# A change to a kernel

A Trainium2 kernel in Tile. Each change is traced through the code before it is run; then its result is given, and at the end why.

## The kernel

This version passes the check below.

~~~python
import math
from contextlib import ExitStack
import concourse.bass as bass
import concourse.tile as tile
from concourse import mybir
from concourse.masks import make_identity
from concourse._compat import with_exitstack
F32 = mybir.dt.float32
AF = mybir.ActivationFunctionType
ALU = mybir.AluOpType
AX = mybir.AxisListType
PSUM = bass.MemoryType.PSUM
P = 128
D = 512
NT = 256
T = NT // P
DC = D // P
H = 16
HD = D // H
Q = H // 4
JC = 512
SUB = JC // P
NPRE = 9
LN_EPS = 1e-5
SCALE = 1.0 / math.sqrt(HD)
(R_L0X_B, R_L0A_BV, R_L0A_BO, R_L1X_BV, R_L1X_BO, R_L1A_BV, R_L1A_BO, R_LN_G, R_LN_B) = range(9)
NROWS = 9
C_L0A_BQ, C_L0A_BK, C_L1X_BQ, C_L1X_BK, C_L1A_BQ, C_L1A_BK = range(6)
NCOLS = 6
@with_exitstack
def perceiver_kernel(
    ctx: ExitStack,
    tc: tile.TileContext,
    x_d, ctx_d, rows_d, cols_d, gate_rows_d,
    l0x_w_d, l0a_wqkv_d, l0a_wo_d, l0g_w_d, l0e_d,
    l1x_w_d, l1a_wqkv_d, l1a_wo_d, l1g_w_d, l1e_d, l1b1_d, l1b2_d,
    out_d,
):
    nc = tc.nc
    NCH = ctx_d.shape[0]
    NE0 = l0e_d.shape[0] - 1
    I0 = 384
    IC0 = I0 // P
    NE1, NHF = l1e_d.shape[0], l1e_d.shape[1]
    FH = l1b1_d.shape[2] // NHF * P
    FC = FH // P
    const = ctx.enter_context(tc.tile_pool(name="const", bufs=1))
    work = ctx.enter_context(tc.tile_pool(name="work", bufs=2))
    small = ctx.enter_context(tc.tile_pool(name="small", bufs=4))
    psum = ctx.enter_context(tc.tile_pool(name="psum", bufs=2, space=PSUM))
    def bank(tag, bufs, shape=None):
        return psum.tile(shape or [P, 512], F32, tag=tag, name=f"ps_{tag}", bufs=bufs)
    def ps_sc(shape=None):
        return bank("sc", 4, shape)
    def ps_mm(shape=None):
        return bank("sc", 4, shape)
    def ps_kv():
        return bank("kv", 2)
    def ps_ac(shape=None):
        return bank("ac", 2, shape)
    ctx_scope = ExitStack()
    kvp = ctx_scope.enter_context(tc.tile_pool(name="kvp", bufs=3, side="right"))
    dram = ctx_scope.enter_context(
        tc.tile_pool(name="dram", bufs=1, space=bass.MemoryType.DRAM)
    )
    early_scope = ExitStack()
    early = early_scope.enter_context(tc.tile_pool(name="early", bufs=2, side="right"))
    x = const.tile([P, T, D], F32, name="x")
    nc.sync.dma_start(out=x, in_=x_d.rearrange("(t p) d -> p t d", p=P))
    rows = const.tile([P, NROWS, D], F32, name="rows")
    nc.gpsimd.dma_start(out=rows, in_=rows_d.partition_broadcast(P))
    grow = const.tile([P, NE0 + NE1], F32, name="grow")
    nc.gpsimd.dma_start(out=grow, in_=gate_rows_d.partition_broadcast(P))
    cols = const.tile([P, NCOLS, DC], F32, name="cols")
    nc.gpsimd.dma_start(out=cols, in_=cols_d)
    l0g_w = const.tile([P, DC, NE0], F32, name="l0g_w")
    nc.gpsimd.dma_start(out=l0g_w, in_=l0g_w_d)
    l1g_w = const.tile([P, DC, NE1], F32, name="l1g_w")
    nc.gpsimd.dma_start(out=l1g_w, in_=l1g_w_d)
    l1b1 = const.tile([P, NE1, NHF * FC], F32, name="l1b1")
    nc.gpsimd.dma_start(out=l1b1, in_=l1b1_d)
    l1b2 = const.tile([NE1, D], F32, name="l1b2")
    nc.gpsimd.dma_start(out=l1b2, in_=l1b2_d)
    ident = const.tile([P, P], F32, name="ident")
    make_identity(nc, ident)
    eps = const.tile([P, 1], F32, name="eps")
    nc.vector.memset(eps, LN_EPS)
    tri = const.tile([P, NE0, NE0], F32, name="tri")
    nc.gpsimd.memset(tri, 1.0)
    nc.gpsimd.affine_select(
        out=tri, in_=tri, compare_op=ALU.is_ge, fill=0.0, base=-1,
        pattern=[[1, NE0], [-1, NE0]], channel_multiplier=0,
    )
    band = const.tile([P, 2 * P], F32, name="band")
    nc.gpsimd.memset(band, 0.0)
    nc.gpsimd.affine_select(
        out=band, in_=band, compare_op=ALU.is_ge, fill=-1e30, base=-1,
        pattern=[[1, 2 * P]], channel_multiplier=-1,
    )
    nc.gpsimd.affine_select(
        out=band, in_=band, compare_op=ALU.is_ge, fill=-1e30, base=P,
        pattern=[[-1, 2 * P]], channel_multiplier=1,
    )
    halves = const.tile([P, P], F32, name="halves")
    nc.gpsimd.memset(halves, 0.0)
    nc.gpsimd.memset(halves[0:64, 64:128], -9e15)
    nc.gpsimd.memset(halves[64:128, 0:64], -9e15)
    class InOrder:
        def __lshift__(self, ins):
            tc.keep_in_program_order(ins)
    queue = InOrder()
    def norm_stats(src):
        st = small.tile([P, 6], F32, tag="bn_st", name="bn_st")
        nc.vector.bn_stats(out=st, in_=src)
        mv = small.tile([P, 2], F32, tag="bn_mv", name="bn_mv")
        nc.vector.bn_aggr(out=mv, in_=st)
        sd = small.tile([P, 1], F32, tag="bn_sd", name="bn_sd")
        nc.scalar.activation(sd, mv[:, 1:2], AF.Sqrt, bias=eps)
        rs = small.tile([P, 1], F32, tag="bn_rs", name="bn_rs")
        nc.vector.reciprocal(rs, sd)
        return mv[:, 0:1], rs
    def norm_T(roll=0, fill=None):
        xT = work.tile([P, DC, NT], F32, tag="xT", name="xT", bufs=1)
        for t in range(T):
            mean, rs = norm_stats(x[:, t, :])
            xn = work.tile([P, D], F32, tag="xn", name="xn")
            nc.vector.tensor_scalar(xn, x[:, t, :], mean, rs, ALU.subtract, ALU.mult)
            if t == 0 and fill:
                fill(2)
            tp = ps_mm([P, DC, P])
            for dc in range(DC):
                queue << nc.tensor.transpose(tp[:, dc, :], xn[:, dc * P : (dc + 1) * P], ident)
            at = (t * P - roll) % NT
            first = min(P, NT - at)
            nc.vector.tensor_copy(xT[:, :, at : at + first], tp[:, :, :first])
            if first < P:
                nc.vector.tensor_copy(xT[:, :, : P - first], tp[:, :, first:])
        return xT
    def add_rows(t, ps, row):
        tmp = work.tile([P, D], F32, tag="tmp", name="tmp")
        nc.vector.tensor_add(tmp, ps, rows[:, row, :])
        nc.vector.tensor_add(x[:, t, :], x[:, t, :], tmp)
    def feature_major(res, w, f0, xT, col, scale=None):
        for fc in range(DC):
            ps = ps_mm([P, NT])
            for dc in range(DC):
                queue << nc.tensor.matmul(
                    ps, w[:, dc, f0 + fc * P : f0 + (fc + 1) * P], xT[:, dc, :],
                    start=dc == 0, stop=dc == DC - 1,
                )
            b = cols[:, col, fc : fc + 1]
            if scale is None:
                nc.vector.tensor_scalar(res[:, fc, :], ps, b, None, ALU.add)
            else:
                nc.vector.tensor_scalar(res[:, fc, :], ps, b, scale, ALU.add, ALU.mult)
    def project_out(oT, w, row):
        for t in range(T):
            ps = ps_mm()
            for dc in range(DC):
                queue << nc.tensor.matmul(
                    ps, oT[:, dc, t * P : (t + 1) * P], w[:, dc, :],
                    start=dc == 0, stop=dc == DC - 1,
                )
            add_rows(t, ps, row)
    def self_attention(xT, wo, col_q, row_v, row_o, blocks, load_qkv, roll=0, fill=None):
        fill = fill or (lambda n: None)
        with tc.tile_pool(name="sa", bufs=1) as sa:
            v = sa.tile([P, T, D], F32, name="v_sa")
            oT = sa.tile([P, DC, NT], F32, name="oT")
            qT = sa.tile([P, DC, NT], F32, name="qT_sa")
            kT = sa.tile([P, DC, NT], F32, name="kT_sa")
            with tc.tile_pool(name="saw", bufs=1) as saw:
                wqkv = load_qkv(saw)
                xT = xT()
                feature_major(qT, wqkv, 0, xT, col_q)
                feature_major(kT, wqkv, D, xT, col_q + 1)
                for t in range(T):
                    ps = ps_mm()
                    for dc in range(DC):
                        queue << nc.tensor.matmul(
                            ps, xT[:, dc, t * P : (t + 1) * P], wqkv[:, dc, 2 * D : 3 * D],
                            start=dc == 0, stop=dc == DC - 1,
                        )
                    nc.vector.tensor_add(v[:, t, :], ps, rows[:, row_v, :])
            with tc.tile_pool(name="sas", bufs=2) as sas:
                attention_blocks(sas, qT, kT, v, oT, blocks, roll, fill)
            fill(1)
            project_out(oT, wo, row_o)
    def attention_blocks(sas, qT, kT, v, oT, blocks, roll, fill):
        def weights(t, qp):
            keys, mask = blocks[t]
            k0, nk = keys[0] * P, len(keys) * P
            mask_b = mask.unsqueeze(1).to_broadcast([P, 2, nk])
            sc = [ps_sc([P, 2, 256]) for _ in range(4)]
            for i in range(2):
                for r in range(4):
                    part = slice(32 * r, 32 * r + 32)
                    queue << nc.tensor.matmul(
                        sc[r][:, i, :nk],
                        qT[part, 2 * qp + i, t * P : (t + 1) * P],
                        kT[part, 2 * qp + i, k0 : k0 + nk],
                        start=True, stop=True,
                    )
            e = sas.tile([P, 4, 2, nk], F32, tag="e_sa", name="e_sa", padded_shape=[P, 4, 2, 256])
            nm = small.tile([P, 4, 2], F32, tag="nm_sa", name="nm_sa")
            sm = small.tile([P, 4, 2], F32, tag="sm_sa", name="sm_sa")
            for r in range(4):
                s = sas.tile([P, 2, nk], F32, tag="s_sa", name="s_sa", padded_shape=[P, 2, 256])
                nc.vector.scalar_tensor_tensor(
                    s, sc[r][:, :, :nk], SCALE, mask_b, ALU.mult, ALU.add
                )
                nc.vector.tensor_reduce(nm[:, r, :], s, AX.X, ALU.max, negate=True)
                for i in range(2):
                    nc.scalar.activation(
                        e[:, r, i, :], s[:, i, :], AF.Exp, bias=nm[:, r, i : i + 1],
                        accum_out=sm[:, r, i : i + 1],
                    )
            rc = small.tile([P, 4, 2], F32, tag="rc_sa", name="rc_sa")
            nc.vector.reciprocal(rc, sm)
            for r in range(4):
                nc.vector.tensor_mul(
                    e[:, r], e[:, r], rc[:, r].unsqueeze(2).to_broadcast([P, 2, nk])
                )
            return e
        def attend(t, qp, e):
            keys, _ = blocks[t]
            pT = sas.tile([P, 4, 2, 2, P], F32, tag="pT", name="pT", bufs=1)
            for r in range(4):
                tp = ps_ac([P, 2, 2, P])
                for i in range(2):
                    for kb in range(len(keys)):
                        queue << nc.tensor.transpose(tp[:, i, kb, :], e[:, r, i, kb * P : (kb + 1) * P], ident)
                nc.any.tensor_copy(pT[:, r, :, : len(keys), :], tp[:, :, : len(keys), :])
            av = ps_mm([P, 2, P])
            for i in range(2):
                for kb, kt in enumerate(keys):
                    for r in range(4):
                        h = 4 * (2 * qp + i) + r
                        queue << nc.tensor.matmul(
                            av[32 * r : 32 * r + 32, i, :],
                            v[:, kt, h * HD : (h + 1) * HD],
                            pT[:, r, i, kb, :],
                            start=kb == 0 and i == 0, stop=kb == len(keys) - 1,
                            skip_group_check=True,
                        )
            at = (t * P + roll) % NT
            first = min(P, NT - at)
            q2 = slice(2 * qp, 2 * qp + 2)
            nc.vector.tensor_copy(oT[:, q2, at : at + first], av[:, :, :first])
            if first < P:
                nc.vector.tensor_copy(oT[:, q2, : P - first], av[:, :, first:])
        pending = None
        for t in range(T):
            for qp in range(Q // 2):
                e = weights(t, qp)
                fill(2 if pending is None else 1)
                if pending is not None:
                    attend(*pending)
                pending = (t, qp, e)
        fill(1)
        attend(*pending)
    def top_k_mask(vals, n, k):
        other = vals.unsqueeze(1).to_broadcast([P, n, n])
        own = vals.unsqueeze(2).to_broadcast([P, n, n])
        gt = work.tile([P, n, n], F32, tag="tk_gt", name="tk_gt")
        nc.vector.tensor_tensor(gt, other, own, ALU.is_gt)
        eq = work.tile([P, n, n], F32, tag="tk_eq", name="tk_eq")
        nc.vector.tensor_tensor(eq, other, own, ALU.is_equal)
        nc.vector.tensor_mul(eq, eq, tri[:, :n, :n])
        nc.vector.tensor_add(gt, gt, eq)
        rank = small.tile([P, n], F32, tag="tk_rank", name="tk_rank")
        nc.vector.tensor_reduce(rank, gt, AX.X, ALU.add)
        mask = small.tile([P, n], F32, tag="tk_mask", name="tk_mask")
        nc.vector.tensor_scalar(mask, rank, float(k), None, ALU.is_lt)
        return mask
    def gate_logits(xT, t, w, n):
        ps = ps_mm([P, n])
        for dc in range(DC):
            queue << nc.tensor.matmul(
                ps, xT[:, dc, t * P : (t + 1) * P], w[:, dc, :],
                start=dc == 0, stop=dc == DC - 1,
            )
        return ps
    l1x_wkv = kvp.tile([P, 2, DC, D], F32, name="l1x_wkv", bufs=1)
    nc.sync.dma_start(out=l1x_wkv, in_=l1x_w_d[:, 1:3])
    w_key, w_value = l1x_wkv[:, 0], l1x_wkv[:, 1]
    def key_unit(ct, kT, fc):
        ps = ps_kv()
        for dc in range(DC):
            queue << nc.tensor.matmul(
                ps, w_key[:, dc, fc * P : (fc + 1) * P], ct[:, dc, :],
                start=dc == 0, stop=dc == DC - 1,
            )
            if dc == DC - 1:
                queue << nc.scalar.activation(
                    kT[:, fc, :], ps, AF.Identity, bias=cols[:, C_L1X_BK, fc : fc + 1]
                )
            yield
    def value_unit(ct, v, s):
        ps = ps_kv()
        for dc in range(DC):
            queue << nc.tensor.matmul(
                ps, ct[:, dc, s * P : (s + 1) * P], w_value[:, dc, :],
                start=dc == 0, stop=dc == DC - 1,
            )
            if dc == DC - 1:
                queue << nc.vector.tensor_add(v, ps, rows[:, R_L1X_BV, :])
            yield
    def run(unit):
        for _ in unit:
            pass
    csum = const.tile([P, DC, NCH], F32, name="csum")
    kv_d = [dram.tile([2, P, DC * JC], F32, name=f"kv{c}") for c in range(NPRE)]
    summed = set()
    def chunk_sum(c, ct):
        if c not in summed:
            summed.add(c)
            nc.vector.tensor_reduce(csum[:, :, c], ct, AX.X, ALU.add)
    def load_sum(c):
        ct = kvp.tile([P, DC, JC], F32, tag="ct", name="ct")
        nc.sync.dma_start(out=ct, in_=ctx_d[c])
        chunk_sum(c, ct)
    def early_load(c):
        ct = early.tile([P, DC, JC], F32, tag="ck", name="ck")
        nc.sync.dma_start(out=ct, in_=ctx_d[c])
        chunk_sum(c, ct)
        return ct
    def early_chunk(c, ct):
        kT = kvp.tile([P, DC, JC], F32, tag="kT", name="kT", bufs=2)
        for fc in range(DC):
            run(key_unit(ct, kT, fc))
            if fc == DC - 1:
                nc.gpsimd.dma_start(out=kv_d[c][0], in_=kT.rearrange("p c j -> p (c j)"))
            yield
        for s in range(SUB):
            v = kvp.tile([P, D], F32, tag="v", name="v", bufs=6)
            run(value_unit(ct, v, s))
            nc.gpsimd.dma_start(out=kv_d[c][1][:, s * D : (s + 1) * D], in_=v)
            yield
    FIRST = 7
    first = [early_load(0), early_load(1)]
    rest = list(range(FIRST, NCH))
    for c in range(FIRST):
        units = early_chunk(c, first[c])
        n = min(8, len(rest)) if c + 1 < FIRST else len(rest)
        for k in range(2 * SUB):
            for c2 in rest[n * k // 8 : n * (k + 1) // 8]:
                load_sum(c2)
            next(units, 0)
        for _ in units:
            pass
        rest = rest[n:]
        if c + 2 < FIRST:
            first.append(early_load(c + 2))
    def early_rest():
        for c in range(FIRST, NPRE):
            yield from early_chunk(c, early_load(c))
    unmade = early_rest()
    def early_fill(n):
        for _ in range(n):
            next(unmade, 0)
    l0a_scope = ExitStack()
    l0w = l0a_scope.enter_context(tc.tile_pool(name="l0w", bufs=1))
    l0a_wo = l0w.tile([P, DC, D], F32, name="l0a_wo")
    with tc.tile_pool(name="l0xw", bufs=1) as l0xw:
        l0x_w = l0xw.tile([P, 2 * DC, D], F32, name="l0x_w")
        nc.sync.dma_start(out=l0x_w, in_=l0x_w_d)
        nc.sync.dma_start(out=l0a_wo, in_=l0a_wo_d)
        cmean = const.tile([P, DC], F32, name="cmean")
        nc.vector.tensor_reduce(cmean, csum, AX.X, ALU.add)
        nc.vector.tensor_scalar(cmean, cmean, 1.0 / (NCH * JC), None, ALU.mult)
        cmean_b = const.tile([P, DC, P], F32, name="cmean_b")
        nc.vector.tensor_copy(cmean_b, cmean.unsqueeze(2).to_broadcast([P, DC, P]))
        xT = norm_T()
        pss = [ps_mm() for _ in range(T)]
        for k in range(2 * DC):
            for t in range(T):
                lhsT = xT[:, k, t * P : (t + 1) * P] if k < DC else cmean_b[:, k - DC, :]
                queue << nc.tensor.matmul(pss[t], lhsT, l0x_w[:, k, :], start=k == 0, stop=k == 2 * DC - 1)
        for t in range(T):
            add_rows(t, pss[t], R_L0X_B)
    def l0a_qkv(pool):
        w = pool.tile([P, DC, 3 * D], F32, name="l0a_wqkv")
        nc.sync.dma_start(out=w, in_=l0a_wqkv_d)
        return w
    self_attention(
        lambda: norm_T(fill=early_fill), l0a_wo, C_L0A_BQ, R_L0A_BV, R_L0A_BO,
        [([0], band[:, P:]), ([0, 1], band)], l0a_qkv, fill=early_fill,
    )
    l0a_scope.close()
    moe_scope = ExitStack()
    moe0 = moe_scope.enter_context(tc.tile_pool(name="moe0", bufs=2))
    xT = norm_T(fill=early_fill)
    early_fill(NPRE * 2 * SUB)
    comb = []
    for t in range(T):
        ps = gate_logits(xT, t, l0g_w, NE0)
        score = small.tile([P, NE0], F32, tag="score", name="score")
        nc.scalar.activation(score, ps, AF.Sigmoid)
        sb = small.tile([P, NE0], F32, tag="sb", name="sb")
        nc.vector.tensor_add(sb, score, grow[:, :NE0])
        g = sb.rearrange("p (g e) -> p g e", g=4)
        pair = small.tile([P, 4, 6], F32, tag="pair", name="pair")
        nc.vector.tensor_add(pair[:, :, 0:3], g[:, :, 0:3], g[:, :, 1:4])
        nc.vector.tensor_add(pair[:, :, 3:5], g[:, :, 0:2], g[:, :, 2:4])
        nc.vector.tensor_add(pair[:, :, 5:6], g[:, :, 0:1], g[:, :, 3:4])
        gs = small.tile([P, 4], F32, tag="gs", name="gs")
        nc.vector.tensor_reduce(gs, pair, AX.X, ALU.max)
        gm = top_k_mask(gs, 4, 2)
        low = small.tile([P, 4], F32, tag="low", name="low")
        nc.vector.tensor_scalar(low, gm, 1.0, 1e30, ALU.subtract, ALU.mult)
        m = small.tile([P, NE0], F32, tag="msk", name="msk")
        m3 = m.rearrange("p (g e) -> p g e", g=4)
        nc.vector.tensor_mul(m3, g, gm.unsqueeze(2).to_broadcast([P, 4, 4]))
        nc.vector.tensor_add(m3, m3, low.unsqueeze(2).to_broadcast([P, 4, 4]))
        sel = top_k_mask(m, NE0, 4)
        w = small.tile([P, NE0], F32, tag="w0", name="w0")
        nc.vector.tensor_mul(w, score, sel)
        den = small.tile([P, 1], F32, tag="den", name="den")
        nc.vector.tensor_reduce(den, w, AX.X, ALU.add)
        nc.vector.tensor_scalar(den, den, 1e-20, None, ALU.add)
        nc.vector.reciprocal(den, den)
        cb = const.tile([P, NE0], F32, name=f"comb{t}")
        nc.vector.tensor_scalar(cb, w, den, 2.5, ALU.mult, ALU.mult)
        comb.append(cb)
    def moe0_out(e, hT, wt):
        w2 = wt[:, 2 * DC * I0 :].rearrange("p (i h) -> p i h", h=D)
        for t in range(T):
            ps = ps_ac()
            for ic in range(IC0):
                queue << nc.tensor.matmul(
                    ps, hT[:, ic, t * P : (t + 1) * P], w2[:, ic, :],
                    start=ic == 0, stop=ic == IC0 - 1,
                )
            if e < NE0:
                nc.vector.scalar_tensor_tensor(
                    x[:, t, :], ps, comb[t][:, e : e + 1], x[:, t, :], ALU.mult, ALU.add
                )
            else:
                nc.vector.tensor_add(x[:, t, :], x[:, t, :], ps)
    pending = None
    for e in range(NE0 + 1):
        wt = moe0.tile([P, 2 * DC * I0 + IC0 * D], F32, tag="we0", name="we0", bufs=3)
        nc.sync.dma_start(out=wt, in_=l0e_d[e])
        w1 = wt[:, : DC * I0].rearrange("p (c i) -> p c i", c=DC)
        w3 = wt[:, DC * I0 : 2 * DC * I0].rearrange("p (c i) -> p c i", c=DC)
        hT = moe0.tile([P, IC0, NT], F32, tag="hT0", name="hT0")
        for ic in range(IC0):
            gu = ps_sc([P, 2, NT])
            for k, wk in enumerate((w1, w3)):
                for dc in range(DC):
                    queue << nc.tensor.matmul(
                        gu[:, k, :], wk[:, dc, ic * P : (ic + 1) * P], xT[:, dc, :],
                        start=dc == 0, stop=dc == DC - 1,
                    )
            sg = work.tile([P, NT], F32, tag="sg", name="sg")
            nc.scalar.activation(sg, gu[:, 0, :], AF.Silu)
            nc.vector.tensor_mul(hT[:, ic, :], sg, gu[:, 1, :])
        if pending is not None:
            moe0_out(*pending)
        pending = (e, hT, wt)
    moe0_out(*pending)
    moe_scope.close()
    early_scope.close()
    with tc.tile_pool(name="xa", bufs=2) as xa:
        l1x_wqo = xa.tile([P, 2, DC, D], F32, name="l1x_wqo", bufs=1)
        for k, i in enumerate((0, 3)):
            nc.sync.dma_start(out=l1x_wqo[:, k], in_=l1x_w_d[:, i])
        wo = l1x_wqo[:, 1]
        late = list(range(NPRE, NCH))
        sequence, n = [], 0
        for k in range(NCH):
            if n * NCH <= k * NPRE and n < NPRE:
                sequence.append(n)
                n += 1
            else:
                sequence.append(late[k - n])
        cts, kTs, vs_of = {}, {}, {}
        made = set()
        def load(c):
            cts[c] = kvp.tile([P, DC, JC], F32, tag="ct", name="ct")
            nc.sync.dma_start(out=cts[c], in_=ctx_d[c])
        def keys(k, fc):
            if k == len(late):
                return
            c = late[k]
            if fc == 0:
                kTs[c] = kvp.tile([P, DC, JC], F32, tag="kT", name="kT", bufs=2)
            yield from key_unit(cts[c], kTs[c], fc)
            made.add(("k", c, fc))
        def values(k, s):
            c = late[k]
            v = vs_of[c, s] = kvp.tile([P, D], F32, tag="v", name="v", bufs=6)
            yield from value_unit(cts[c], v, s)
            made.add(("v", c, s))
        def projections():
            load(late[0])
            for fc in range(DC):
                yield from keys(0, fc)
            for k in range(len(late)):
                if k + 1 < len(late):
                    load(late[k + 1])
                for s in range(SUB):
                    yield from values(k, s)
                    yield from keys(k + 1, s)
        stream = projections()
        total, done = len(late) * 2 * SUB * DC, 0
        def fill(upto):
            nonlocal done
            while done < upto and next(stream, 0) is None:
                done += 1
        def need(what):
            while what not in made:
                fill(done + 1)
        fill(DC * DC)
        qT = xa.tile([P, DC, NT], F32, name="qT", bufs=1)
        feature_major(qT, l1x_wqo[:, 0], 0, norm_T(), C_L1X_BQ, SCALE)
        acc = [ps_ac([P, 2, NT]) for _ in range(2)]
        def restore(c):
            kTs[c] = xa.tile([P, DC, JC], F32, tag="kTp", name="kTp", bufs=1)
            nc.sync.dma_start(out=kTs[c].rearrange("p c j -> p (c j)"), in_=kv_d[c][0])
            vp = xa.tile([P, SUB, D], F32, tag="vp", name="vp", bufs=1)
            nc.sync.dma_start(out=vp.rearrange("p s d -> p (s d)"), in_=kv_d[c][1])
            for s in range(SUB):
                vs_of[c, s] = vp[:, s, :]
        def scores(c, s, qp, e, nm, sm, then):
            sc = [ps_sc([P, 2, NT]) for _ in range(4)]
            for i in range(2):
                for r in range(4):
                    part = slice(32 * r, 32 * r + 32)
                    queue << nc.tensor.matmul(
                        sc[r][:, i, :],
                        kTs[c][part, 2 * qp + i, s * P : (s + 1) * P],
                        qT[part, 2 * qp + i, :],
                        start=True, stop=True,
                    )
            for r in range(4):
                queue << nc.vector.tensor_reduce(
                    nm[:, 2 * qp : 2 * qp + 2, r], sc[r], AX.X, ALU.max, negate=True
                )
                if r == 1:
                    then()
                for i in range(2):
                    q = 2 * qp + i
                    queue << nc.scalar.activation(
                        e[:, 4 * i + r, :], sc[r][:, i, :], AF.Exp,
                        bias=nm[:, q, r : r + 1], accum_out=sm[:, q, r : r + 1],
                    )
        def attend(first, last, qp, es, v):
            for i in range(2):
                for r in range(4):
                    h = 4 * (2 * qp + i) + r
                    queue << nc.tensor.matmul(
                        acc[qp][32 * r : 32 * r + 32, i, :],
                        v[:, h * HD : (h + 1) * HD], es[qp][:, 4 * i + r, :],
                        start=first and i == 0, stop=last, skip_group_check=True,
                    )
        def scaled(c, s, sm):
            rc = small.tile([P, H], F32, tag="rc", name="rc")
            queue << nc.vector.reciprocal(rc, sm.rearrange("p q r -> p (q r)"))
            vs = xa.tile([P, D], F32, tag="vs", name="vs", bufs=3)
            queue << nc.vector.tensor_mul(
                vs.rearrange("p (h d) -> p h d", h=H),
                vs_of[c, s].rearrange("p (h d) -> p h d", h=H),
                rc.unsqueeze(2).to_broadcast([P, H, HD]),
            )
            return vs
        halves_of = NCH * SUB * 2
        pending, n = None, 0
        for c in sequence:
            if c < NPRE:
                restore(c)
            for s in range(SUB):
                if c >= NPRE:
                    for fc in range(DC):
                        need(("k", c, fc))
                nm = small.tile([P, Q, 4], F32, tag="nm", name="nm")
                sm = small.tile([P, Q, 4], F32, tag="sm", name="sm")
                es = []
                for qp in range(2):
                    e = xa.tile([P, H // 2, NT], F32, tag="e", name="e", bufs=4)
                    es.append(e)
                    def then():
                        if qp == 0 and pending is not None:
                            pending[1][1] = scaled(*pending[2])
                    scores(c, s, qp, e, nm, sm, then)
                    n += 1
                    fill(-(-total * n // halves_of))
                    if qp == 1 and c >= NPRE:
                        need(("v", c, s))
                    if pending is not None:
                        attend(*pending[0], qp, *pending[1])
                pending = ((n == 2, n == halves_of), [es, None], (c, s, sm))
        pending[1][1] = scaled(*pending[2])
        for qp in range(2):
            attend(*pending[0], qp, *pending[1])
        oT = xa.tile([P, DC, NT], F32, tag="oT", name="oT", bufs=1)
        for qp in range(2):
            queue << nc.vector.tensor_copy(oT[:, 2 * qp : 2 * qp + 2, :], acc[qp])
        project_out(oT, wo, R_L1X_BO)
    ctx_scope.close()
    ffn_scope = ExitStack()
    ffn = ffn_scope.enter_context(tc.tile_pool(name="ffn", bufs=2, side="right"))
    with tc.tile_pool(name="l1a", bufs=1) as l1a:
        l1a_wo = l1a.tile([P, DC, D], F32, name="l1a_wo")
        nc.sync.dma_start(out=l1a_wo, in_=l1a_wo_d)
        def l1a_qkv(pool):
            w = pool.tile([P, DC, 3 * D], F32, name="l1a_wqkv")
            nc.sync.dma_start(out=w, in_=l1a_wqkv_d)
            return w
        self_attention(
            lambda: norm_T(roll=64), l1a_wo, C_L1A_BQ, R_L1A_BV, R_L1A_BO,
            [([0], halves), ([1], halves)], l1a_qkv, roll=64,
        )
    xT = norm_T()
    probs = []
    y = const.tile([P, T, D], F32, name="y")
    for t in range(T):
        ps = gate_logits(xT, t, l1g_w, NE1)
        lg = small.tile([P, NE1], F32, tag="lg", name="lg")
        nc.vector.tensor_add(lg, ps, grow[:, NE0:])
        nc.vector.tensor_scalar(lg, lg, 1.0 / 0.9, None, ALU.mult)
        keep = top_k_mask(lg, NE1, 2)
        nm = small.tile([P, 1], F32, tag="nm1", name="nm1")
        nc.vector.tensor_reduce(nm, lg, AX.X, ALU.max, negate=True)
        ex = small.tile([P, NE1], F32, tag="ex", name="ex")
        nc.scalar.activation(ex, lg, AF.Exp, bias=nm)
        nc.vector.tensor_mul(ex, ex, keep)
        sm = small.tile([P, 1], F32, tag="sm1", name="sm1")
        nc.vector.tensor_reduce(sm, ex, AX.X, ALU.add)
        nc.vector.reciprocal(sm, sm)
        pr = const.tile([P, NE1], F32, name=f"probs{t}")
        nc.vector.tensor_scalar(pr, ex, sm, None, ALU.mult)
        probs.append(pr)
        tp = ps_mm([NE1, P])
        queue << nc.tensor.transpose(tp, pr, ident)
        prT = small.tile([NE1, P], F32, tag="prT", name="prT")
        nc.vector.tensor_copy(prT, tp)
        ps = ps_mm()
        queue << nc.tensor.matmul(ps, prT, l1b2, start=True, stop=True)
        nc.vector.tensor_copy(y[:, t, :], ps)
    def ffn_out(e, hT, wt):
        w2 = wt[:, DC * FH :].rearrange("p (f h) -> p f h", h=D)
        for t in range(T):
            ps = ps_ac()
            for fc in range(FC):
                queue << nc.tensor.matmul(
                    ps, hT[:, fc, t * P : (t + 1) * P], w2[:, fc, :],
                    start=fc == 0, stop=fc == FC - 1,
                )
            nc.vector.scalar_tensor_tensor(
                y[:, t, :], ps, probs[t][:, e : e + 1], y[:, t, :], ALU.mult, ALU.add
            )
    pending = None
    for e in range(NE1):
        for hf in range(NHF):
            wt = ffn.tile([P, DC * FH + FC * D], F32, tag="we1", name="we1", bufs=4)
            nc.sync.dma_start(out=wt, in_=l1e_d[e, hf])
            w1 = wt[:, : DC * FH].rearrange("p (c f) -> p c f", c=DC)
            hT = ffn.tile([P, FC, NT], F32, tag="hT1", name="hT1")
            for fc in range(FC):
                ps = ps_sc([P, NT])
                for dc in range(DC):
                    queue << nc.tensor.matmul(
                        ps, w1[:, dc, fc * P : (fc + 1) * P], xT[:, dc, :],
                        start=dc == 0, stop=dc == DC - 1,
                    )
                b = hf * FC + fc
                nc.scalar.activation(hT[:, fc, :], ps, AF.Gelu, bias=l1b1[:, e, b : b + 1])
            if pending is not None:
                ffn_out(*pending)
            pending = (e, hT, wt)
    ffn_out(*pending)
    ffn_scope.close()
    out_v = out_d.rearrange("(t p) d -> p t d", p=P)
    for t in range(T):
        mean, rs = norm_stats(y[:, t, :])
        yn = work.tile([P, D], F32, tag="xn", name="yn")
        nc.vector.tensor_scalar(yn, y[:, t, :], mean, rs, ALU.subtract, ALU.mult)
        nc.vector.tensor_mul(yn, yn, rows[:, R_LN_G, :])
        add_rows(t, yn, R_LN_B)
        nc.sync.dma_start(out=out_v[:, t, :], in_=x[:, t, :])
def _by_partition(w):
    k, n = w.shape
    return w.reshape(k // P, P, n).transpose(1, 0, 2)
def _layout(i):
    import numpy as np
    a = {}
    a["x"] = i["x"].reshape(NT, D)
    a["ctx"] = i["ctx_1024"].reshape(-1, JC, DC, P).transpose(0, 3, 2, 1)
    wqkv1 = i["L1_attn_w_qkv"].reshape(D, H, 3, HD).transpose(0, 2, 1, 3).reshape(D, 3 * D)
    bqkv1 = i["L1_attn_b_qkv"].reshape(H, 3, HD).transpose(1, 0, 2).reshape(3 * D)
    bqkv0 = i["L0_attn_bqkv"]
    a["rows"] = np.stack([
        i["L0_xattn_b"], bqkv0[2 * D :], i["L0_attn_bo"], i["L1_xattn_bv"], i["L1_xattn_bo"],
        bqkv1[2 * D :], i["L1_attn_b_o"], i["L1_ffn_ln_g"], i["L1_ffn_ln_b"],
    ])
    a["cols"] = np.stack([
        bqkv0[:D], bqkv0[D : 2 * D], i["L1_xattn_bq"], i["L1_xattn_bk"], bqkv1[:D], bqkv1[D : 2 * D],
    ]).reshape(NCOLS, DC, P).transpose(2, 0, 1)
    a["gate_rows"] = np.concatenate([i["L0_ffn_gate_bias"], i["L1_ffn_gate_b"]])
    a["l0x_w"] = _by_partition(i["L0_xattn_W"].T)
    a["l0a_wqkv"] = _by_partition(i["L0_attn_Wqkv"].T)
    a["l0a_wo"] = _by_partition(i["L0_attn_Wo"].T)
    a["l0g_w"] = _by_partition(i["L0_ffn_gate_w"].T)
    def packed(parts):
        return np.concatenate([_by_partition(w).reshape(P, -1) for w in parts], axis=1)
    experts = list(zip(i["L0_ffn_w1"], i["L0_ffn_w3"], i["L0_ffn_w2"]))
    experts.append((i["L0_ffn_ws1"], i["L0_ffn_ws3"], i["L0_ffn_ws2"]))
    a["l0e"] = np.stack([packed([w.T for w in e]) for e in experts])
    a["l1x_w"] = np.stack([_by_partition(i[f"L1_xattn_{w}"]) for w in ("Wq", "Wk", "Wv", "Wo")], axis=1)
    a["l1a_wqkv"] = _by_partition(wqkv1)
    a["l1a_wo"] = _by_partition(i["L1_attn_w_o"])
    a["l1g_w"] = _by_partition(i["L1_ffn_gate_w"])
    w1, w2 = i["L1_ffn_w1"], i["L1_ffn_w2"]
    fh = 512
    a["l1e"] = np.stack([
        np.stack([
            packed([w1[e][:, f : f + fh], w2[e][f : f + fh]]) for f in range(0, w1.shape[2], fh)
        ])
        for e in range(w1.shape[0])
    ])
    ne, f = i["L1_ffn_b1"].shape
    a["l1b1"] = i["L1_ffn_b1"].reshape(ne, f // P, P).transpose(2, 0, 1)
    a["l1b2"] = i["L1_ffn_b2"]
    return {k: np.ascontiguousarray(v) for k, v in a.items()}
def kernel(**inputs):
    import numpy as _np
    import concourse.bacc as _bacc
    import concourse.tile as _tile
    from concourse import mybir as _mybir
    from concourse.bass_utils import run_bass_kernel_spmd as _run
    nc = _bacc.Bacc("TRN2", target_bir_lowering=False, num_devices=1)
    arrays, args = {}, []
    for name, a in _layout({k: _np.asarray(v) for k, v in inputs.items()}).items():
        arrays[f"in_{name}_dram"] = a
        args.append(nc.dram_tensor(f"in_{name}_dram", a.shape, _mybir.dt.from_np(a.dtype), kind="ExternalInput").ap())
    args.append(nc.dram_tensor("out_0_dram", (NT, D), F32, kind="ExternalOutput").ap())
    with _tile.TileContext(nc) as tc:
        perceiver_kernel(tc, *args)
    r = _run(nc, [arrays], core_ids=[0])
    return r.results[0]["out_0_dram"].reshape(1, NT, D)
~~~

## The check

Each version is built for the chip and then run in the instruction-level simulator with its race detector on. The run must end, and the outputs must be finite and agree with the reference within bounds. A version can fail by a data race, a semaphore race, a deadlock, NaN or inf, wrong values, a read of memory that it has not written, or a refusal by the build. The simulator fills memory that was never written with NaN and refuses most reads of bytes that still belong to an earlier tile. Tile gives a tile its slot at its first write; tiles of one tag take their slots in the order in which the code first writes them, while other ready work may be reordered; a deadlock over slots is found when the kernel is built. The race detector takes semaphore waits and drains, with what follows from them, as order. Queue order serves between TensorE's matmuls and transposes, except in the row-tile case below; on another engine it does not order a compute instruction's write after an earlier compute instruction's read, whatever the distance. It also counts as data races, when nothing orders them, two engines on one PSUM bank and 32-partition quadrant, reads included; two matmuls from different row tiles of one tiling mode into one bank and quadrant; and two Pool instructions in which different Q7 cores both read or both write the same 16 partitions, the cores being counted from each operand's start partition. A wait on an engine's compute instruction covers its earlier compute instructions. Most reads of SBUF or PSUM bytes last written under another tensor's name are refused, padding included.

## Change 1, to the kernel above

~~~diff
--- before.py
+++ after.py
@@ -565,7 +565,7 @@
                 rc.unsqueeze(2).to_broadcast([P, H, HD]),
             )
             return vs
-        halves_of = NCH * SUB * 2
+        halves_of, lead = NCH * SUB * 2, done
         pending, n = None, 0
         for c in sequence:
             if c < NPRE:
@@ -585,7 +585,7 @@
                             pending[1][1] = scaled(*pending[2])
                     scores(c, s, qp, e, nm, sm, then)
                     n += 1
-                    fill(-(-total * n // halves_of))
+                    fill(lead + -(-(total - lead) * n // halves_of))
                     if qp == 1 and c >= NPRE:
                         need(("v", c, s))
                     if pending is not None:
~~~

### Trace

1. The diff, in order.
 - Hunk 1: `halves_of, lead = NCH * SUB * 2, done` adds a Python integer. No buffer or bank is named.
 - Hunk 2: the `fill` target becomes `lead + ceil((total - lead) * n / halves_of)`. This moves the trace positions of `key_unit` and `value_unit`, so it touches tags `kT` (bufs=2), `v` (bufs=6), `ct` (bufs=3) and PSUM tag `kv` (2 banks).

2. Value of `lead`. `fill(DC * DC)` runs before it with DC=4, so `done` is 16 and `lead` is 16. `fill` is nested and `done` is its nonlocal, so reading it in the enclosing body is legal. At n = halves_of the target is `total`, as before, so every unit is still made.

3. Step numbering in `projections`. Keys of late chunk 0 take steps 1 to 16. Then, for every late chunk k but the last, v(k,s) ends at 16+32k+8s+4, and keys(k+1,s) end at 16+32k+8s+8. With L = NCH-9 the sum is 16+32(L-1)+16 = 32L, equal to `total`.

4. NCH comes from the input shape, which is not printed. Since `late[0]` exists, NCH exceeds 9. The early phase loads up to 8 extra chunks beside each of FIRST=7 chunks, which suits about 64: rest is 57, taken as six eights and a nine. The trips below use 64, with 32 as a second case. For 64, total is 1760 and halves_of is 512. The old rate is 3.4375 steps per half; the new one is 1744/512 = 3.406, starting from 16.

5. `sequence`: k=0 gives restored chunk 0, and k=1 gives late[0], chunk 9. Halves 1 to 8 serve the restored chunk, which reads tag `kTp`. Halves 9 to 16 serve late[0], which reads its `kT` through the scores matmuls. Its last readers are at n=16.

6. Do the `v` slots overrun? v6 needs the slot of v0. Its write ends at step 16+48+4=68, reached at n=16, since 52/3.406=15.3. v0 is read by `scaled`, called from `then` at n=11. The reader comes first. Around a middle restored chunk, v34 ends at n=81; v28 is s=0 of late[7] at position 9, read by `scaled` at n=75. Near the end, v202 ends at n=476; v196 belongs to late[49] at position 58 and is read at n=467. This tag holds.

7. Do the two `kT` slots overrun? The kT of late[2] reuses the slot of late[0]. Its first write is the Identity activation at the end of keys(2,0), step 16+32+8=56.
 - Old target: n=16 gives 55 and n=17 gives 59. The write was traced after the n=16 scores, the last readers.
 - New target: n=11 gives 16+38=54 and n=12 gives 16+41=57. The write is therefore traced at n=12, ahead of the scores at n=13 to 16 that still read late[0].
 `need` only raises `done`, so it cannot delay the write.

8. Can the scheduler move that write later? It is `queue << nc.scalar.activation(...)`, put through `tc.keep_in_program_order`. The Exp activations of n=13 to 16 are also queued and follow it on ScalarE. The activation waits for late[0]'s kT to be released, which needs the n=16 scores. Tag `sc` has four banks; each scores call takes all four and frees them through its Exps. The n=13 scores may fill them, but their Exps stand behind the blocked activation, so the n=14 scores get no bank. The n=16 scores are never reached. The cycle is closed.

9. Does another NCH avoid it? For 32, the new rate is 720/256=2.8125. At n=15 the target is 16+43=59, past 56, while n=16 still reads late[0]: the same cycle. In general the rate is 4-38/NCH, and 40 steps by n=15 needs NCH of at least 29. A context of 16 chunks would escape at this first point, but that fits the early schedule poorly.

10. Remaining places. At the last half the target is `total`. `ct` for late[2] is loaded at step 49, and with three slots it does not need that of late[0], whose values finish at step 44. Operands, shapes and banks are unchanged, so no legality or space question opens.

11. Weighing: the kT slot cycle is fixed by program order and holds on every schedule at the likely sizes. The forecast is a deadlock over slots, found when the kernel is built, before any value is computed. The unprinted NCH is the only doubt.

Verdict before the run: it deadlocks (chance of passing: 5 in 100).

### Result

The version deadlocked.

~~~text
DeadlockException: Deadlock detected!
Tile kTp_6010 (needed by I-6011, InstDMACopy from kernel.py::521) is waiting for a slot of tag 'kTp' (without tag= or offset=, a tile's tag is its name) of pool 'xa' (bufs=1); all of that tag's slots are held by kTp_4346.
Tile ct_3584 (needed by I-3585, InstDMACopy from kernel.py::482) is waiting for a slot of tag 'ct' (without tag= or offset=, a tile's tag is its name) of pool 'kvp' (bufs=3); all of that tag's slots are held by ct_2394, ct_2754, ct_3169.
Tile vp_6012 (needed by I-6013, InstDMACopy from kernel.py::523) is waiting for a slot of tag 'vp' (without tag= or offset=, a tile's tag is its name) of pool 'xa' (bufs=1); all of that tag's slots are held by vp_4348.
Tile kT_2835 (needed by I-2880, InstActivation from kernel.py::295) is waiting for a slot of tag 'kT' (without tag= or offset=, a tile's tag is its name) of pool 'kvp' (bufs=2); all of that tag's slots are held by kT_2278, kT_2428.
Tile ps_sc_2935 (needed by I-2939, InstMatmult from kernel.py::531) is waiting for a slot of tag 'sc' of pool 'psum' (bufs=4); all of that tag's slots are held by ps_sc_2894, ps_sc_2895, ps_sc_2896, ps_sc_2897.
If the tiles on a line above must be live at the same time, raise bufs= for their tag or give some of them another tag.
  line 739, in kernel: with _tile.TileContext(nc) as tc:
~~~

## Trying a fix

Steps 7 and 8 found it: `kT_2835`, first written by activation I-2880, needs a slot held by `kT_2278` and `kT_2428`; matmul I-2939 waits for `ps_sc_2935` behind `ps_sc_2894` to `ps_sc_2897`. The raised `fill` target must stay below each reused kT write until the last scores on its slot.

~~~diff
--- before.py
+++ after.py
@@ -567,5 +567,5 @@
             return vs
         halves_of, lead = NCH * SUB * 2, done
-        pending, n = None, 0
+        pending, n, read = None, 0, 0
         for c in sequence:
             if c < NPRE:
@@ -586,5 +586,8 @@
                     scores(c, s, qp, e, nm, sm, then)
                     n += 1
-                    fill(lead + -(-(total - lead) * n // halves_of))
+                    if qp == 1 and s == SUB - 1 and c >= NPRE:
+                        read += 1
+                    held = 2 * SUB * DC * (read + 1) + DC * DC + 2 * DC - 1
+                    fill(min(held, lead + -(-(total - lead) * n // halves_of)))
                     if qp == 1 and c >= NPRE:
                         need(("v", c, s))
~~~

With `read` late chunks scored, `held` is 32 * read + 55, one step before the activation that reuses the next kT slot, so every later crossing is covered too. Keys and values demanded by `need` end at 32m+16 and at most 32m+44, below the cap. The target never exceeds the change's pace, so the `v` margin stays; the last target is still `total`. No memory is added. The residual risk is another queue cycle after a held burst. Chance of passing: 90 in 100.

The patched version passed the check.

The run confirms the order of kT writes and reads at this input's size; the patched version was not run on a chip. The patch cures the fault for the check and keeps the lead wherever `held` does not bind. It gives up even pacing there: steps wait, then follow in a burst. By step 8's argument it waits one half longer than the slot needs. The same cap holds back the `v` writes, which come from the same stream, and the `v` slots keep their margin.

## Why change 1 failed

The rule is that a slot's next first write, queued in program order, must not stand ahead of work that the releasing reads need. It comes from the two `kT` slots and the four `sc` banks. Before the change only the pace protected `late[0]`: the old target at half 16 is 55 with 64 chunks and 52 with 48, so step 56 came later.

On a chip. The build stops while the instructions are being ordered, so no program exists and nothing reaches a chip.

The trace in hindsight. The forecast was right, by the right cause. Steps 7 and 8 decided it.

Step 6 is false in "reached at n=16": 15 × 3.40625 = 51.09, rounded up to 52, so step 68 falls at n=15; v0 is still read earlier, at n=11.

Step 9 is false in "NCH of at least 29": with the rounding up, 28 gives 16+40=56 at n=15. The n=15 test is itself too loose. A write traced at n=15 has only the n=16 scores behind it, and these still get the `sc` banks that the n=15 Exps, queued ahead of the write, release. By step 8's own argument the write must be traced by n=14, which needs NCH of at least 32 (39.375 rounds up to 40).

Step 4 rested on a guess, "about 64". The ids speak against it: `kTp_6010` follows `kTp_4346` by 1664, about four `ct` spacings of 415, so likely five chunks per restored one, where 64 would give seven. The cycle holds at either size. The result settles the step 11 doubt that NCH might be small enough to escape. The cap in the patched version is written in terms of `read`, so it does not depend on that size.

To carry over. When a change makes a producer stream run further ahead of its consumers, find the step that first writes each reused slot and the last read that frees it, and check that nothing the read still needs is kept in program order behind that write. Tracing the read first is enough for this but not always necessary: here a write traced one half before the last scores still does no harm.
